# A change to a kernel

A Trainium2 kernel in raw Bass. Each change is traced through the code before it is run; then its result is given, and at the end why.

## The inputs

The reference program's inputs, by name, type and shape:

~~~text
x: float32 [100000, 128]
src: int32 [50000]
dst: int32 [50000]
edge_attr_48: float32 [50000, 48]
edge_weight: float32 [50000]
L0_gnn_W: float32 [512, 128]
L0_gnn_b: float32 [128]
L1_gnn_u: float32 [64, 16]
L1_gnn_W1: float32 [288, 256]
L1_gnn_b1: float32 [256]
L1_gnn_W2: float32 [256, 128]
L1_gnn_b2: float32 [128]
L2_gnn_Wq: float32 [128, 128]
L2_gnn_bq: float32 [128]
L2_gnn_Wk: float32 [128, 128]
L2_gnn_bk: float32 [128]
L2_gnn_Wv: float32 [128, 128]
L2_gnn_bv: float32 [128]
L2_gnn_Wskip: float32 [128, 128]
L2_gnn_bskip: float32 [128]
~~~

## The kernel

This version passes the check below. Parts that the changes do not touch are left out, as marked.

~~~python
from contextlib import ExitStack
import concourse.bass as bass
from concourse import mybir
F32 = mybir.dt.float32
BF16 = mybir.dt.bfloat16
I32 = mybir.dt.int32
# ... lines 7 to 17 stand in the diff
ZW = P + 4
DIG = 9
# ... lines 20 to 22 left out
def gnn_kernel(nc, x_fm, x_rows, src_g, dst_g, dnext_g, src_flat, dst_flat, w_flat, attr_fm,
               W0, b0, u, W1, b1, W2, b2, Wq, bq, Wk, bk, Wv, bv, Ws, bs, out):
    N_PAD, E_PAD = x_rows.shape[0], w_flat.shape[0]
    NI = N_PAD // (SL * G)
    EI = E_PAD // (SL * G)
    EC = E_PAD // P
# ... lines 29 to 31 left out
    HID = W1.shape[1]
    HC = HID // P
    UF = u.shape[1]
    DPP = NI // 2
# ... lines 36 to 38 left out
    with ctx:
        def sb(name, shape, dt=F32):
            return ctx.enter_context(nc.sbuf_tensor(name, shape, dt))
# ... lines 42 to 65 left out
        def S(name, s=""):
            key = f"{first_of(name)[0]}{s if by_slot(name) else ''}"
            if key not in sems:
                sems[key] = ctx.enter_context(nc.semaphore(key))
            return sems[key]
        Z1N = dram("Z1N", [N_PAD, ZW])
        Z2E = dram("Z2E", [E_PAD + 1, P])
        XT = dram("XT", [N_PAD, 3 * P])
# ... lines 74 to 92 left out
        bank = [ctx.enter_context(nc.psum_tensor(f"bank{b}", [P, T, P], F32)) for b in range(8)]
        bT1, bTR, bH0, bH1, bMLP, bSK, bIN, bBK = bank
        bH = [bH0, bH1]
        ident = sb("ident", [P, P])
        W0I = sb("W0I", [P, 4, P])
# ... lines 98 to 104 left out
        W2s = sb("W2s", [P, HC, P])
        Wqs, Wks, Wvs = sb("Wqs", [P, P]), sb("Wks", [P, P]), sb("Wvs", [P, P])
        bqc, bkc, bvc = sb("bqc", [P, 1]), sb("bkc", [P, 1]), sb("bvc", [P, 1])
        WsI = sb("WsI", [P, P])
# ... lines 109 to 114 stand in the diff
        bres2 = sb("bres2", [1, 3, P])
        bsp = sb("bsp", [1, 3, 3, P], BF16)
# ... lines 117 to 126 left out
        notlast, last = early("notlast", [P, EC]), early("last", [P, EC])
# ... lines 128 to 147 left out
        before, rest, ones = early("before", [P, P], BF16), early("rest", [P, P], BF16), early("ones", [P, P], BF16)
# ... lines 149 to 158 left out
        def slots(name, shape, dt=F32):
            return [sb(f"{name}{s}", shape, dt) for s in range(SL)]
# ... lines 161 to 166 left out
        xc = slots("xc", [P, T, 3, P])
        x1, x2, x3 = ([c[:, :, k, :] for c in xc] for k in range(3))
        x1T = slots("x1T", [P, G])
        hT = [slots(f"hT{c}_", [P, G]) for c in range(HC)]
# ... lines 171 to 178 stand in the diff
            return t[:, :, :].rearrange("p t f -> p (t f)")
        def flat(t):
            return t[:, :, :].rearrange("p t f -> p (t f)")
        att, mnt, atr = ([flat(a) for a in z] for z in zin)
# ... lines 183 to 188 left out
        def at(eng, name, s, count):
            count = count + BASE.get(name, 0)
            if isinstance(count, int) and count <= 0:
                return
            eng.wait_ge(S(name, s), count if by_slot(name) else count * SL + (s + 1 - SL))
            if eng.engine == mybir.EngineType.SP:
                eng.sem_inc(S("go_sp"), 1)
        def ready(eng, name, s, i, n=1):
            at(eng, name, s, (i + 1) * n)
        def reuse(eng, name, s, i, n=1):
            at(eng, name, s, i * n)
        def prior(eng, name, s, i):
            if s > 0:
                at(eng, name, s - 1, i + 1)
            else:
                at(eng, name, SL - 1, i)
# ... lines 205 to 208 left out
        def steps(eng, n, *stages):
            def iteration(i):
                for s in range(SL):
                    for stage, lag in stages:
                        back = (s - lag) // SL
                        if not isinstance(i, int) or 0 <= i + back < n:
                            stage(i + back, (s - lag) % SL)
            most = max(lag for _, lag in stages)
            apart = 2 if most else 1
            for i in range(apart):
                iteration(i)
            with eng.Fori(apart, n) as i:
                iteration(i)
            for i in range(n, n + -(-most // SL)):
                iteration(i)
        def all_slots(eng, name, count):
            if by_slot(name):
                for s in range(SL):
                    at(eng, name, s, count)
            else:
                at(eng, name, SL - 1, count)
        block = ctx.enter_context(nc.Block())
        ctx.enter_context(nc.allow_non_contiguous_dma(reason="index tables of four words per partition"))
        def seq(k, i):
            return i + k * EI
# ... lines 234 to 242 stand in the diff
            if isinstance(count, int) and count <= 0:
# ... lines 244 to 246 left out
        def _(sp):
# ... lines 248 to 346 left out
                def stage(i, s):
                    at(sp, "gathered", s, seq(k, i) * 64)
                    index_load(idx[s], name, edge_group(i, s, rev), S("ld_idx", s))
                return stage
            def scatter_index(k, name, rev=False):
                def stage(i, s):
                    at(sp, "scattered", s, seq(k, i) * 64)
                    index_load(sct[s], name, edge_group(i, s, rev), S("ld_sct", s))
# ... lines 355 to 358 left out
                def stage(i, s):
                    at(sp, "scanned", s, seq(k, i))
                    pair_load(fwB[s], ("s_same", "s_w"), i * SL + s, S("ld_row", s))
                return stage
            def z_store(k):
                def stage(i, s):
                    g = i * SL + s
                    ready(sp, "scanned", s, seq(k, i))
                    sp.dma_start(ZT[k][:, epos(g)], zT[s][:, :]).then_inc(S("st_zT", s), 16)
                    if k == 1:
                        ready(sp, "z_rows", s, seq(1, i))
                        sp.dma_start(Z2E[bass.ds(g * G + 1, G), :].rearrange("(t p) f -> p t f", p=P),
                                     zE[s][:, :, 0:P]).then_inc(S("st_z2", s), 16)
                return stage
            def rows_of(table, g):
                return table[bass.ds(g * G, G), :].rearrange("(p t) f -> p t f", t=T)
            for k in range(2):
                def node_load(i, s):
# ... lines 377 to 391 stand in the diff
                    sp.dma_start(rows_of(out, c * SL + s), x4[s][:, :, :]).then_inc(S("st_x4", s), 16)
# ... lines 393 to 399 stand in the diff
            def attr_load(i, s):
# ... lines 401 to 406 left out
            def attr_store(i, s):
                g = i * SL + s
                ready(sp, "attr_mean", s, i)
                sp.dma_start(ATT[:, epos(g)], att[s][0:AK, :]).then_inc(S("st_att", s), 16)
# ... lines 411 to 421 left out
            def att_load(i, s):
                g = edge_group(i, s, True)
                reuse(sp, "hidden", s, ci("d", i))
                sp.dma_start(att[s][0:AK, :], ATT[:, epos(g)]).then_inc(S("ld_att", s), 16)
# ... lines 426 to 451 left out
        def _(pool):
# ... lines 453 to 487 left out
                def stage(i, s):
                    at(pool, "turned", s, seq(k, i))
                    if k == 1:
                        reuse(pool, "coded", s, i)
                    ready(pool, "ld_idx", s, seq(k, i), 16)
                    gather([x_rows, Z1N, Z2E, x_rows][k], ZW if k == 1 else P, gat[s], idx[s], S("gathered", s))
# ... lines 494 to 503 left out
            all_slots(pool, "coded", EI)
# ... lines 505 to 515 stand in the diff
            def dst_gather(i, s):
                at(pool, "x1_turned", s, ci("d", i))
# ... lines 518 to 529 left out
            def att_gather(i, s):
                at(pool, "turned", s, seq(4, i))
                ready(pool, "ld_idx", s, seq(5, i), 16)
# ... lines 533 to 543 stand in the diff
            all_slots(pool, "scattered2", EI * 64)
            def fin_gather(i, s):
# ... lines 546 to 548 left out
                reuse(pool, "fin_scaled", s, i)
                ready(pool, "ld_idx2", s, seq(1, i), 16)
# ... lines 551 to 557 stand in the diff
        @block.tensor
        def _(pe):
            pe.wait_ge(S("ident"), 1)
            pe.wait_ge(S("triangles"), 2)
            def count(i, s):
                for j in range(T):
                    if j == 0:
                        at(pe, "parts_hot", s, i + 1)
                    first = isinstance(i, int) and i + s + j == 0
# ... lines 567 to 571 left out
            for k in (1, 2):
# ... lines 573 to 577 left out
                def rank(i, s):
                    first = isinstance(i, int) and i + s == 0
# ... lines 580 to 599 left out
            for c in range(HC):
                mm = pe.matmul(bT1[:, c, 0:1], W1u[:, c * P:(c + 1) * P], ucol[:, :], start=True, stop=True)
# ... lines 602 to 608 stand in the diff
                for t in range(T):
                    mm = pe.transpose(dst[:, t, :], tiles[t], ident[:, :])
                return mm
            def z_turn(k):
                def stage(i, s):
                    at(pe, "gathered", s, (seq({4: 5, 5: 6}.get(k, k), i) + 1) * 64)
                    if k == 3:
                        prior(pe, "x_src", s, i)
                    elif k == 4:
                        prior(pe, "att_src", s, i)
                    else:
                        prior(pe, "weighted", s, seq(min(k, 3), i))
                    turn(bIN, [gat[s][:, t, 0:P] for t in range(T)]).then_inc(S("turned", s), 1)
                return stage
            def z_back(k):
                def stage(i, s):
                    ready(pe, "scanned", s, seq(k if k < 2 else 3, i))
                    if k < 2:
                        prior(pe, "z_rows", s, seq(k, i))
                    else:
                        prior(pe, "fin_sum", s, i)
                    turn(bBK, [zT[s][:, t * P:(t + 1) * P] for t in range(T)]).then_inc(S("back", s), 1)
# ... lines 631 to 648 left out
            def bias(bank_, k):
# ... lines 650 to 687 left out
            def chain_d1(kind, i, s):
# ... lines 689 to 692 left out
                else:
                    ahead = (s + 2) // SL
                    last = {"node": EI, "s": EI}[kind]
                    if isinstance(i, int) and (i * SL + s) % (last * SL) + 2 >= last * SL:
                        at(pe, "x1T", SL - 1, c - i % last + last)
                    else:
                        at(pe, "x1T", (s + 2) % SL, c + ahead + 1)
                turn(bTR, [x2[s][:, t, :] for t in range(T)]).then_inc(S("x2_turned", s), 1)
# ... lines 701 to 707 stand in the diff
                for t in range(T):
                    mm = pe.matmul(dst[:, t, :], lhs[:, t, :], WsI[:, :], start=False, stop=True,
# ... lines 710 to 716 left out
                steps(pe, EI, (of("node", chain_b1, c), 1), (of("node", chain_a, c), 0),
                      (of("node", chain_b2, c), 1), (of("node", chain_d1, c), 3), (of("node", chain_c, c), 2),
                      (z_turn(k), 0), (of("node", chain_d2, c), 3), (z_back(k), 1))
# ... lines 720 to 724 left out
            all_slots(pe, "x2T", NI + EI)
            all_slots(pe, "x_src", EI)
# ... lines 727 to 733 stand in the diff
            all_slots(pe, "x1T", NI + 2 * EI)
            def att_q(i, s):
                ready(pe, "ld_x2d", s, i, 32)
                prior(pe, "q_out", s, i)
                pe.matmul(bT1[:, :, :], Wqs[:, :], x2d[s][:, :], start=True, stop=True).then_inc(S("q_mm", s), 1)
# ... lines 739 to 745 left out
            def att_alpha(i, s):
                ready(pe, "qk", s, i)
                prior(pe, "centred", s, i)
                pe.matmul(bSK[:, :, :], heads[:, :], prod[s][:, :], start=True, stop=True).then_inc(S("alpha", s), 1)
# ... lines 750 to 766 left out
        def _(act):
# ... lines 768 to 771 left out
            act.wait_ge(S("b1u"), 1)
# ... lines 773 to 794 stand in the diff
            def z_rows(k):
                def stage(i, s):
                    ready(act, "back", s, seq(k, i))
                    if k == 0:
                        reuse(act, "scattered", s, i, 64)
                    else:
                        reuse(act, "st_z2", s, i, 16)
                    evac(zE[s][:, :, 0:P], bBK[:, :, :], S("z_rows", s))
                return stage
            def x1_out(kind, first=0):
                def stage(i, s):
                    c = ci(kind, i + first)
                    ready(act, "x1_turned", s, c)
                    reuse(act, "hidden", s, c)
                    evac(x1T[s][:, :], flat(bIN if kind == "d" else bTR), S("x1T", s))
                return stage
            def relu(kind, first=0):
                def stage(i, s):
                    c = ci(kind, i + first)
                    ready(act, "hidden", s, c)
                    reuse(act, "mlp", s, c)
                    for h in range(HC):
                        a = act.activation(hT[h][s][:, :], flat(bH[h]), ACT.Relu, bias=b1u[:, h:h + 1])
                    a.then_inc(S("relu", s), 1)
                return stage
            def x2_out(kind, first=0):
                def stage(i, s):
                    c = ci(kind, i + first)
                    ready(act, "x2_turned", s, c)
# ... lines 824 to 856 stand in the diff
                evac(xs[s][:, :], flat(bIN), S("att_src", s))
            def att_q(i, s):
                ready(act, "q_mm", s, i)
                reuse(act, "qk", s, i)
                act.activation(qT[s][:, :], flat(bT1), ACT.Identity, bias=bqc[:, :]).then_inc(S("q_out", s), 1)
            def att_exp(i, s):
                ready(act, "delta", s, i)
                reuse(act, "agg", s, i)
                act.activation(dec[s], dlt[s], ACT.Exp).then_inc(S("decay", s), 1)
# ... lines 866 to 876 stand in the diff
            dve.memset(W1m[:, :], 0.0).then_inc(S("init_w1"), 1)
# ... lines 878 to 883 stand in the diff
            dve.wait_ge(S("heads0"), 1)
# ... lines 885 to 903 left out
            dve.drain()
            for k in range(2):
                dve.tensor_scalar(parts_i[:, k, 1, :], parts_i[:, k, 0, :], HB - 1, None, ALU.bitwise_and)
            dve.drain()
# ... lines 908 to 923 left out
            dve.tensor_scalar(samem[:, :], samem[:, :], 2.0, None, ALU.mult).then_inc(S("flags"), 1)
            dve.tensor_scalar(ctmp[:, :], geq[:, :], float(BIG), None, ALU.mult)
            dve.tensor_scalar(ctmp2[:, :], gdst[:, :], 3.0, None, ALU.mult)
            dve.drain()
            dve.tensor_tensor(tabs["d_out"][:, :], ctmp[:, :], gdst[:, :], ALU.add).then_inc(S("d_tabs"), 1)
            dve.tensor_copy(tabs["d_x1"][:, :], ctmp2[:, :]).then_inc(S("d_tabs"), 1)
            dve.tensor_scalar(tabs["d_x2s"][:, :], gsrc[:, :], 3.0, 1.0, ALU.mult, ALU.add).then_inc(S("d_tabs"), 1)
            dve.tensor_tensor(ctmp[:, :], ctmp[:, :], ctmp2[:, :], ALU.add).then_inc(S("d_tabs"), 1)
            dve.drain()
            dve.tensor_scalar(tabs["d_x2_out"][:, :], ctmp[:, :], 1.0, None, ALU.add).then_inc(S("d_tabs"), 1)
            dve.tensor_scalar(tabs["d_x3_out"][:, :], ctmp[:, :], 2.0, None, ALU.add).then_inc(S("d_tabs"), 1)
# ... lines 935 to 937 left out
            dve.drain()
            dve.memset(ctmp[:, :], 0.0)
            dve.drain()
# ... lines 941 to 946 left out
            dve.scalar_tensor_tensor(out=ctmp[:, :], in0=allsame[:, :], scalar=ccol[:, 0:1], in1=cntl[:, :],
                                     op0=ALU.mult, op1=ALU.add).then_inc(S("prep"), 1)
            dve.wait_ge(S("prep"), 3)
# ... lines 950 to 957 stand in the diff
                if k < 2:
# ... lines 959 to 976 left out
            dve.tensor_copy(hist_s[:, :], bT1[0:2 * HA, 0, 0:2 * HB]).then_inc(S("hist"), 1)
# ... lines 978 to 980 left out
            dve.drain()
            for k in range(2):
                dve.tensor_tensor(base[:, k, :], hscan[:, k, :], hist[:, k, :], ALU.subtract).then_inc(S("bases"), 1)
            for k in (1, 2):
                pair = (bH0, bH1) if k == 1 else (bMLP, bSK)
                def one_hot(i, s, j):
                    tiles_done(dve, "before", tile_no(k - 1, i, s, j - 1))
# ... lines 988 to 997 left out
                def rank(i, s):
# ... lines 999 to 1005 left out
                        tiles_done(dve, "before", tile_no(k - 1, i, s, j + 1))
# ... lines 1007 to 1011 left out
                    dve.tensor_scalar(idx[s][:, :], pos4[s][:, :], 1.0, None, ALU.add).then_inc(S("ranked", s), 1)
# ... lines 1013 to 1020 left out
            dve.drain()
            dve.scalar_tensor_tensor(out=bout[:, :, :], in0=bout[:, :, :], scalar=float(BIG), in1=pb[1][:, :, :, 0],
                                     op0=ALU.mult, op1=ALU.add).then_inc(S("blocks"), 1)
# ... lines 1024 to 1028 left out
            dve.tensor_scalar(tabs["s_x3d"][:, :], tdst, 3.0, 2.0, ALU.mult, ALU.add).then_inc(S("s_tabs"), 1)
            dve.tensor_scalar(tabs["s_x3s"][:, :], tsrc, 3.0, 2.0, ALU.mult, ALU.add).then_inc(S("s_tabs"), 1)
            prepared(dve)
            for s in range(SL):
                dve.memset(zE[s][:, :, :], 0.0)
# ... lines 1034 to 1073 stand in the diff
                    c = seq(k, i)
                    ready(dve, "turned", s, seq(5 if k == 3 else k, i))
                    ready(dve, "ld_row", s, c, 16)
                    dve.tensor_tensor(msg[s][:, :], flat(bIN), wB[s][:, :], ALU.mult).then_inc(S("weighted", s), 1)
                    if k == 1:
                        dve.tensor_copy(codes[:, bass.ds((i * SL + s) * T, T)], gat[s][:, :, P]
                                        ).then_inc(S("coded", s), 1)
                return stage
            def z_scan(k):
                def stage(i, s):
                    c = seq(k, i)
                    if k < 3:
                        reuse(dve, "st_zT", s, c, 16)
                    if k != 2:
                        at(dve, "back", s, i + (k if k < 2 else 2) * EI)
                    ready(dve, "weighted", s, c)
                    prior(dve, "scanned", s, c)
                    dve.tensor_tensor_scan(zT[s][:, :], fB[s][:, :], msg[s][:, :], zT[s - 1][:, G - 1:G],
                                           ALU.mult, ALU.add).then_inc(S("scanned", s), 1)
                    if k == 0:
                        reuse(dve, "scattered", s, i, 64)
# ... lines 1095 to 1142 stand in the diff
            dve.drain()
            def attr_scan(i, s):
# ... lines 1145 to 1149 left out
                dve.tensor_tensor_scan(att[s][AM:AK, :], fmB[s][AM:AK, :], atr[s][AM:AK, :],
                                       att[s - 1][AM:AK, G - 1:G], ALU.min, ALU.max).then_inc(S("attr_sums", s), 1)
            def attr_mean(i, s):
                ready(dve, "attr_sums", s, i)
# ... lines 1154 to 1161 stand in the diff
            dve.wait_ge(S("carry0"), 2)
            def x2_select(i, s):
                ready(dve, "x2_turned", s, ci("d", i))
                ready(dve, "ld_last", s, i, 16)
                dve.tensor_tensor(msg[s][:, :], flat(bTR), f2B[s][:, :], ALU.mult).then_inc(S("x2sel", s), 1)
            def x2_carry(i, s):
                reuse(dve, "st_x2d", s, i, 16)
                ready(dve, "x2sel", s, i)
# ... lines 1170 to 1176 stand in the diff
                reuse(dve, "alpha", s, i)
                dve.scalar_tensor_tensor(out=prod[s][:, :], in0=flat(bMLP), scalar=bkc[:, 0:1], in1=qT[s][:, :],
                                         op0=ALU.add, op1=ALU.mult).then_inc(S("qk", s), 1)
            def att_max(i, s):
# ... lines 1181 to 1186 left out
                dve.tensor_copy(mbuf[s][:, 0:1], mbuf[s - 1][:, G:G + 1]).then_inc(S("maxed", s), 1)
                ready(dve, "maxed", s, i)
                reuse(dve, "decay", s, i)
                dve.tensor_tensor(dlt[s], fmB[s][:, :], mbuf[s][:, 0:G], ALU.min).then_inc(S("decayed", s), 1)
                reuse(dve, "weight", s, i)
                dve.tensor_tensor(elt[s], flat(bSK), mbuf[s][:, 1:G + 1], ALU.subtract).then_inc(S("centred", s), 1)
                ready(dve, "decayed", s, i)
                dve.tensor_tensor(dlt[s], dlt[s], mbuf[s][:, 1:G + 1], ALU.subtract).then_inc(S("delta", s), 1)
            def att_weigh(i, s):
                ready(dve, "weight", s, i)
                ready(dve, "v_mm", s, i)
                dve.scalar_tensor_tensor(out=av[s][:, :], in0=flat(bH0), scalar=bvc[:, 0:1], in1=aw[s][:, :],
                                         op0=ALU.add, op1=ALU.mult).then_inc(S("weighted_v", s), 1)
            def att_sum(i, s):
# ... lines 1201 to 1207 left out
            def att_out(i, s):
                ready(dve, "agg_turned", s, i)
                dve.tensor_scalar(dmax[s][:, :], bH1[:, 0, 0:2 * T], 1e-16, None, ALU.max)
                dve.drain()
                dve.reciprocal(rden[s][:, :], dmax[s][:, :])
                dve.drain()
                C = P // 2
                dve.tensor_tensor(flat(aggn[s]).rearrange("p (h c) -> p h c", c=C),
                                  flat(bTR).rearrange("p (h c) -> p h c", c=C),
                                  rden[s][:, :].rearrange("p (h a) -> p h a", a=1).to_broadcast([P, 2 * T, C]),
# ... lines 1218 to 1227 stand in the diff
            dve.memset(den[SL - 1][:, :], 0.0)
# ... lines 1229 to 1236 stand in the diff
            dve.wait_ge(S("sums0"), 2)
            def fin_scale(i, s):
                ready(dve, "gathered2", s, i, 64)
                dve.tensor_scalar(x2T[s][:, :, :], own[s][:, :, :], 1.25, None, ALU.mult
                                  ).then_inc(S("fin_scaled", s), 1)
# ... lines 1242 to 1253 stand in the diff
    from concourse.bass_utils import run_bass_kernel_spmd as run
    a = {k: np.asarray(v) for k, v in inputs.items()}
    N, D = a["x"].shape
    E = a["src"].shape[0]
    N_PAD = -(-(N + 1) // (2 * SL * G)) * 2 * SL * G
    E_PAD = -(-E // (SL * G)) * SL * G
    if N_PAD != 2 * E_PAD:
        N_PAD = max(N_PAD, 2 * E_PAD)
        E_PAD = N_PAD // 2
# ... lines 1263 to 1266 left out
    src = padded(a["src"], E_PAD, N_PAD - 1)
    dst = padded(a["dst"], E_PAD, N_PAD - 1)
# ... lines 1269 to 1296 left out
~~~

## The check

Each version is built for the chip and then run in the instruction-level simulator with its race detector on. The run must end, and the outputs must be finite and agree with the reference within bounds. A version can fail by a data race, a semaphore race, a deadlock, NaN or inf, wrong values, a read of memory that it has not written, or a refusal by the build. The simulator fills memory that was never written with NaN and refuses most reads of bytes that still belong to an earlier tile.

## Change 1, to the kernel above

~~~diff
--- before.py
+++ after.py
@@ -7,11 +7,14 @@
 I16 = mybir.dt.int16
 ALU = mybir.AluOpType
 ACT = mybir.ActivationFunctionType
+AX = mybir.AxisListType
 P = 128
 T = 4
 G = T * P
 SL = 4
 EPS = 1e-5
+VAR4 = 1.0 + EPS / 1.5625
+EPS4 = EPS * EPS / 1.5625
 FMAX = 3.4028234e38
 BIG = 1 << 23
 AM = 64
@@ -109,6 +112,8 @@
         heads = sb("heads", [P, P])
         hsel = sb("hsel", [P, 2])
         epsc = sb("epsc", [P, 1])
+        eps4c = sb("eps4c", [P, 1])
+        wmean = sb("wmean", [P, 4 + HC + 1, 8])
         ones3 = sb("ones3", [3, P], BF16)
         brow = sb("brow", [1, 3, P])
         bres = sb("bres", [1, 3, P])
@@ -171,8 +176,11 @@
         t2, x2T, x4 = slots("t2", [P, T, P]), slots("x2T", [P, T, P]), slots("x4", [P, T, P])
         zin = [slots(f"zin{k}_", [P, T, P]) for k in range(3)]
         mbuf = slots("mbuf", [P, G + 1])
-        lns = [(slots(f"ln{k}st", [P, T, 6]), slots(f"ln{k}mv", [P, T, 2]), slots(f"ln{k}sd", [P, T]),
-                slots(f"ln{k}rs", [P, T]), slots(f"ln{k}nm", [P, T])) for k in range(1, 5)]
+        sqb = mbuf + [sb(f"sq{s}", [P, G]) for s in range(2)]
+        sq = [[sqb[2 * k + s][:, 0:G].rearrange("p (t f) -> p t f", t=T) for s in range(2)] for k in range(3)]
+        lst, lmv = slots("lst", [P, T, 6]), slots("lmv", [P, T, 2])
+        lns = [(slots(f"ln{k}vr", [P, T]), slots(f"ln{k}sd", [P, T]), slots(f"ln{k}rs", [P, T]),
+                slots(f"ln{k}nm", [P, T])) for k in range(1, 5)]
         rden = slots("rden", [P, 2 * T])
         dmax = slots("dmax", [P, 2 * T])
         def flat(t):
@@ -234,9 +242,13 @@
         def ci(kind, i):
             return i + {"node": 0, "s": NI, "d": NI + EI}[kind]
         def li(kind, k, i):
-            return i + {"node": 0, "s": NI, "d": NI + EI, "att": NI + (EI if k == 2 else 0), "fin": NI + EI}[kind]
-        def alone(kind, k):
-            return k == 3 and kind != "fin"
+            if k == 3:
+                return i
+            return i + {"node": 0, "s": NI, "d": NI + EI, "att": NI + EI}[kind]
+        def x3i(kind, i):
+            return i + {"s": 0, "att": EI}[kind]
+        def x4i(kind, i):
+            return i + {"node": 0, "att": NI, "fin": NI + EI}[kind]
         def tile_no(k, i, s, j):
             return (i * SL + s) * T + (k * EC + j)
         def tiles_done(eng, name, count):
@@ -377,15 +389,10 @@
                     c = i + DPP * k
                     reuse(sp, "mm1", s, c)
                     sp.dma_start(flat(xT[s]), x_fm[:, bass.ds((c * SL + s) * G, G)]).then_inc(S("ld_x", s), 16)
-                def x12_store(i, s):
+                def x1_store(i, s):
                     c = i + DPP * k
-                    ready(sp, "ln2_out", s, c)
-                    sp.dma_start(rows_of(XT, c * SL + s)[:, :, 0:2 * P],
-                                 xc[s][:, :, 0:2, :].rearrange("p t k f -> p t (k f)")).then_inc(S("st_x12_", s), 16)
-                def x3_store(i, s):
-                    c = i + DPP * k
-                    ready(sp, "ln3_out", s, c)
-                    sp.dma_start(rows_of(XT, c * SL + s)[:, :, 2 * P:3 * P], x3[s]).then_inc(S("st_x3_", s), 16)
+                    ready(sp, "ln1_out", s, c)
+                    sp.dma_start(rows_of(XT, c * SL + s)[:, :, 0:P], x1[s]).then_inc(S("st_x1_", s), 16)
                 def x4_store(i, s):
                     c = i + DPP * k
                     ready(sp, "ln4_out", s, c)
@@ -393,7 +400,7 @@
                 stages = [(node_load, 0), (gather_index(k, "s_dst"), 0), (spmm_rows(k), 0)]
                 if k == 0:
                     stages += [(scatter_index(0, "s_out"), 1)]
-                steps(sp, EI, *stages, (z_store(k), 3), (x12_store, 4), (x3_store, 5), (x4_store, 6))
+                steps(sp, EI, *stages, (x1_store, 2), (z_store(k), 3), (x4_store, 5))
             sp.wait_ge(S("s_ztab"), 1)
             table_store("s_z")
             sp.wait_ge(S("st_tab"), 16 * 11)
@@ -505,11 +512,10 @@
             steps(pool, EI, (z_gather(2), 0))
             def source_scatter(i, s):
                 ready(pool, "ld_sct", s, seq(1, i), 16)
-                ready(pool, "ln3_out", s, ci("s", i))
+                ready(pool, "ln3_out", s, x3i("s", i))
                 scatter(XT, [xc[s][:, t, :, :].rearrange("p k f -> p (k f)") for t in range(T)], sct[s],
                         S("scattered", s))
-            all_slots(pool, "st_x12_", NI * 16)
-            all_slots(pool, "st_x3_", NI * 16)
+            all_slots(pool, "st_x1_", NI * 16)
             steps(pool, EI, (z_gather(3), 0), (source_scatter, 5))
             all_slots(pool, "scattered", 2 * EI * 64)
             all_slots(pool, "turned", 4 * EI)
@@ -533,11 +539,11 @@
                 gather(XT3, P, gat[s], idx[s], S("gathered", s))
             def x3_scatter(i, s):
                 ready(pool, "ld_sct", s, seq(3, i), 16)
-                ready(pool, "ln3_out", s, li("att", 2, i))
+                ready(pool, "ln3_out", s, x3i("att", i))
                 scatter(XT3, [x3[s][:, t, :] for t in range(T)], sct[s], S("scattered", s))
             def out_scatter(i, s):
                 ready(pool, "ld_idx2", s, i, 16)
-                ready(pool, "ln4_out", s, li("att", 3, i))
+                ready(pool, "ln4_out", s, x4i("att", i))
                 scatter(out, [x4[s][:, t, :] for t in range(T)], idx2[s], S("scattered2", s))
             steps(pool, EI, (att_gather, 0), (x3_scatter, 5), (out_scatter, 6))
             all_slots(pool, "scattered", 4 * EI * 64)
@@ -551,7 +557,7 @@
                 gather(XT3, P, own[s], idx2[s], S("gathered2", s))
             def fin_scatter(i, s):
                 ready(pool, "ld_sct", s, seq(4, i), 16)
-                ready(pool, "ln4_out", s, li("fin", 3, i))
+                ready(pool, "ln4_out", s, x4i("fin", i))
                 scatter(out, [x4[s][:, t, :] for t in range(T)], sct[s], S("scattered", s))
             steps(pool, EI, (fin_gather, 0), (fin_scatter, 3))
             all_slots(pool, "scattered", 5 * EI * 64)
@@ -602,7 +608,7 @@
             mm.then_inc(S("u_part"), 1)
             pe.wait_ge(S("b1u"), 1)
             pe.wait_ge(S("s_tabs"), 5)
-            pe.wait_ge(S("W_ready"), 2)
+            pe.wait_ge(S("W_ready"), 5 + HC)
             pe.wait_ge(S("ld_bias"), 48)
             pe.wait_ge(S("consts"), 1)
             def turn(dst, tiles):
@@ -701,7 +707,12 @@
             def chain_d2(kind, i, s):
                 c = ci(kind, i)
                 ready(pe, "x2T", s, c)
-                prior(pe, "ln3_out", s, c)
+                if kind == "node":
+                    prior(pe, "ln4_out", s, x4i("node", i))
+                elif isinstance(i, int) and i == 0 and s == 0:
+                    all_slots(pe, "ln4_out", NI)
+                else:
+                    prior(pe, "ln3_out", s, x3i("s", i))
                 skip(x2T[s], bSK, S("skip", s))
             def skip(lhs, dst, sem):
                 bias(dst, 2)
@@ -727,7 +738,7 @@
             steps(pe, EI, (of("d", chain_b1), 0), (of("d", chain_c), 2), (of("d", chain_d1), 3),
                   (of("d", chain_b2), 1))
             all_slots(pe, "ln1_out", NI + EI)
-            all_slots(pe, "ln3_out", NI + EI)
+            all_slots(pe, "ln3_out", EI)
             all_slots(pe, "t2", NI + 2 * EI)
             all_slots(pe, "relu", NI + 2 * EI)
             all_slots(pe, "x2sel", EI)
@@ -773,22 +784,36 @@
             act.wait_ge(S("consts"), 1)
             def evac(dst, src, sem):
                 act.copy(dst, src).then_inc(sem, 1)
+            def square(kind, k, first=0):
+                def stage(i, s):
+                    c = li(kind, k, i + first)
+                    ready(act, ["mm1", "t2", "skip", "fin_sum"][k], s, i if k == 3 else c)
+                    at(act, f"variance{k}", (s + 2) % SL, c + s // 2)
+                    act.activation(sq[k % 3][s % 2], [bT1, t2[s], bSK, t2[s]][k][:, :, :], ACT.Square
+                                   ).then_inc(S(f"squared{k}", s), 1)
+                return stage
             def std(kind, k, first=0):
                 def stage(i, s):
                     c = li(kind, k, i + first)
-                    _, mv, sd, _, _ = lns[k]
+                    vr, sd, _, _ = lns[k]
                     ready(act, f"variance{k}", s, c)
-                    act.activation(sd[s][:, :], mv[s][:, :, 1], ACT.Sqrt, bias=epsc[:, :],
-                                   scale=1.25 ** 2 if alone(kind, k) else 1.0).then_inc(S(f"deviation{k}", s), 1)
-                return stage
-            def norm(kind, k, src, dst, free, first=0):
-                def stage(i, s):
-                    c = li(kind, k, i + first)
-                    _, _, _, rs, nm = lns[k]
-                    ready(act, f"scale{k}", s, c)
-                    free(i + first, s)
+                    last = kind == "node" and k == 2
+                    act.activation(sd[s][:, :], vr[s][:, :], ACT.Sqrt, bias=(eps4c if last else epsc)[:, :],
+                                   scale=(VAR4 if last else 1.0) / P).then_inc(S(f"deviation{k}", s), 1)
+                return stage
+            def std34(i, s):
+                c = li("att", 2, i)
+                ready(act, "variance2", s, c)
+                act.activation(lns[2][1][s][:, :], lmv[s][:, :, 1], ACT.Sqrt, bias=epsc[:, :])
+                act.activation(lns[3][1][s][:, :], lmv[s][:, :, 1], ACT.Sqrt, bias=eps4c[:, :], scale=VAR4
+                               ).then_inc(S("deviation2", s), 1)
+            def norm(k, dst, free):
+                def stage(i, s):
+                    _, _, rs, nm = lns[k]
+                    ready(act, "scale34", s, i)
+                    free(i, s)
                     for t in range(T):
-                        a = act.activation(dst[s][:, t, :], src(s)[:, t, :], ACT.Identity, bias=nm[s][:, t:t + 1],
+                        a = act.activation(dst[s][:, t, :], t2[s][:, t, :], ACT.Identity, bias=nm[s][:, t:t + 1],
                                            scale=rs[s][:, t:t + 1])
                     a.then_inc(S(f"ln{k + 1}_out", s), 1)
                 return stage
@@ -824,33 +849,20 @@
                     reuse(act, "skip", s, c)
                     evac(x2T[s][:, :, :], bTR[:, :, :], S("x2T", s))
                 return stage
-            def x1_free(kind):
-                def free(i, s):
-                    if kind == "node":
-                        reuse(act, "st_x12_", s, i, 16)
-                    else:
-                        at(act, "scattered", s, seq(1, i) * 64)
-                    reuse(act, "x1_turned", s, ci(kind, i))
-                return free
             for k in range(2):
                 c = DPP * k
-                steps(act, EI, (std("node", 0, c), 0),
-                      (norm("node", 0, lambda s: bT1, x1, x1_free("node"), c), 0), (std("node", 3, c), 4),
-                      (x2_out("node", c), 3), (relu("node", c), 1),
-                      (norm("node", 3, lambda s: x3[s], x4, lambda i, s: reuse(act, "st_x4", s, i, 16), c), 4),
-                      (std("node", 1, c), 2), (z_rows(k), 1), (x1_out("node", c), 0),
-                      (std("node", 2, c), 3),
-                      (norm("node", 2, lambda s: bSK, x3, lambda i, s: reuse(act, "st_x3_", s, i, 16), c), 3))
+                steps(act, EI, (square("node", 0, c), 0), (std("node", 0, c), 0), (x2_out("node", c), 3),
+                      (relu("node", c), 1), (square("node", 1, c), 2), (std("node", 1, c), 2), (z_rows(k), 1),
+                      (x1_out("node", c), 0), (square("node", 2, c), 3), (std("node", 2, c), 3))
             all_slots(act, "st_z2", EI * 16)
-            all_slots(act, "st_x3_", NI * 16)
             def x_src(i, s):
                 ready(act, "turned", s, seq(3, i))
                 reuse(act, "mm1", s, ci("s", i))
                 evac(xT[s][:, :, :], bIN[:, :, :], S("x_src", s))
-            steps(act, EI, (std("s", 0), 1), (relu("s"), 2), (x2_out("s"), 4),
-                  (norm("s", 0, lambda s: bT1, x1, x1_free("s")), 1), (std("s", 1), 3), (x_src, 0), (x1_out("s"), 1), (std("s", 2), 4),
-                  (norm("s", 2, lambda s: bSK, x3, lambda i, s: None), 4))
-            steps(act, EI, (x1_out("d"), 0), (std("d", 1), 2), (relu("d"), 1))
+            steps(act, EI, (square("s", 0), 1), (std("s", 0), 1), (relu("s"), 2), (x2_out("s"), 4),
+                  (square("s", 1), 3), (std("s", 1), 3), (x_src, 0), (x1_out("s"), 1), (square("s", 2), 4),
+                  (std("s", 2), 4))
+            steps(act, EI, (x1_out("d"), 0), (square("d", 1), 2), (std("d", 1), 2), (relu("d"), 1))
             def att_src(i, s):
                 ready(act, "turned", s, seq(4, i))
                 reuse(act, "v_mm", s, i)
@@ -866,11 +878,10 @@
                 act.activation(aw[s][:, :], elt[s], ACT.Exp).then_inc(S("weight", s), 1)
             all_slots(act, "scattered", 2 * EI * 64)
             all_slots(act, "mlp", NI + 2 * EI)
-            steps(act, EI, (att_src, 0), (att_q, 0), (att_exp, 1), (std("att", 3), 4), (std("att", 2), 3),
-                  (norm("att", 2, lambda s: t2[s], x3, lambda i, s: at(act, "scattered", s, seq(3, i) * 64)), 3),
-                  (norm("att", 3, lambda s: x3[s], x4, lambda i, s: reuse(act, "scattered2", s, i, 64)), 4))
-            steps(act, EI, (std("fin", 3), 2),
-                  (norm("fin", 3, lambda s: t2[s], x4, lambda i, s: at(act, "scattered", s, seq(4, i) * 64)), 2))
+            steps(act, EI, (att_src, 0), (att_q, 0), (att_exp, 1), (std34, 3),
+                  (norm(2, x3, lambda i, s: at(act, "scattered", s, seq(3, i) * 64)), 3),
+                  (norm(3, x4, lambda i, s: reuse(act, "scattered2", s, i, 64)), 3))
+            steps(act, EI, (square("fin", 3), 2), (std("fin", 3), 2))
         @block.vector
         def _(dve):
             dve.memset(W1a[:, :], 0.0)
@@ -878,6 +889,7 @@
             dve.memset(zeros[:, :], 0.0).then_inc(S("init_zero"), 1)
             dve.memset(ones3[:, :], 1.0)
             dve.memset(epsc[:, :], EPS)
+            dve.memset(eps4c[:, :], EPS4)
             dve.memset(heads[:, :], 0.0)
             dve.memset(hsel[:, :], 0.0).then_inc(S("heads0"), 1)
             dve.memset(onesE[:, :], 1.0)
@@ -950,8 +962,27 @@
             dve.reciprocal(inv[:, :], ctmp[:, :]).then_inc(S("inv"), 1)
             dve.wait_ge(S("ld_const"), 16 * 19)
             dve.wait_ge(S("ident"), 1)
-            dve.tensor_tensor(W0I[:, 0, :], W0I[:, 0, :], ident[:, :], ALU.add).then_inc(S("W_ready"), 1)
-            dve.tensor_tensor(WsI[:, :], WsI[:, :], ident[:, :], ALU.add).then_inc(S("W_ready"), 1)
+            dve.tensor_tensor(W0I[:, 0, :], W0I[:, 0, :], ident[:, :], ALU.add)
+            dve.tensor_tensor(WsI[:, :], WsI[:, :], ident[:, :], ALU.add)
+            dve.drain()
+            centred_w = [W0I[:, k, :] for k in range(4)] + [W2s[:, c, :] for c in range(HC)] + [WsI[:, :]]
+            for k, w in enumerate(centred_w):
+                dve.bn_stats(wmean[:, k, 0:6], w)
+            dve.drain()
+            for k in range(len(centred_w)):
+                dve.bn_aggr(wmean[:, k, 6:8], wmean[:, k, 0:6])
+            dve.drain()
+            for k, w in enumerate(centred_w):
+                dve.tensor_scalar(w, w, wmean[:, k, 6:7], None, ALU.subtract).then_inc(S("W_ready"), 1)
+            for k in range(3):
+                dve.bn_stats(wmean[0:1, k, 0:6], brow[:, k, :])
+            dve.drain()
+            for k in range(3):
+                dve.bn_aggr(wmean[0:1, k, 6:8], wmean[0:1, k, 0:6])
+            dve.drain()
+            for k in range(3):
+                dve.tensor_scalar(brow[:, k, :], brow[:, k, :], wmean[0:1, k, 6:7], None, ALU.subtract)
+            dve.drain()
             left = brow
             for k in range(3):
                 dve.tensor_copy(bsp[:, k, :, :], left[:, :, :]).then_inc(S("bias_split"), 1)
@@ -1034,40 +1065,23 @@
             dve.memset(zT[SL - 1][:, :], 0.0).then_inc(S("carry0"), 1)
             dve.wait_ge(S("carry0"), 1)
             dve.wait_ge(S("enum"), 1)
-            def stats(k, s, src):
-                st, mv, _, _, _ = lns[k]
-                for t in range(T):
-                    dve.bn_stats(st[s][:, t, :], src[:, t, :])
-                dve.drain()
-                for t in range(T):
-                    a = dve.bn_aggr(mv[s][:, t, :], st[s][:, t, :])
-                a.then_inc(S(f"variance{k}", s), 1)
-            def scale(kind, k, first=0):
+            def power(kind, k, first=0):
                 def stage(i, s):
                     c = li(kind, k, i + first)
-                    _, mv, sd, rs, nm = lns[k]
-                    ready(dve, f"deviation{k}", s, c)
-                    reuse(dve, f"ln{k + 1}_out", s, c)
-                    dve.reciprocal(rs[s][:, :], sd[s][:, :])
-                    dve.drain()
-                    if alone(kind, k):
-                        dve.tensor_scalar(rs[s][:, :], rs[s][:, :], 1.25, None, ALU.mult)
-                        dve.drain()
-                    dve.scalar_tensor_tensor(out=nm[s][:, :], in0=mv[s][:, :, 0], scalar=-1.0, in1=rs[s][:, :],
-                                             op0=ALU.mult, op1=ALU.mult).then_inc(S(f"scale{k}", s), 1)
-                return stage
-            def norm(kind, k, src, dst, free, first=0):
-                def stage(i, s):
-                    c = li(kind, k, i + first)
-                    _, mv, sd, rs, _ = lns[k]
-                    ready(dve, f"deviation{k}", s, c)
+                    ready(dve, f"squared{k}", s, c)
+                    reuse(dve, f"deviation{k}", s, c)
+                    dve.tensor_reduce(lns[k][0][s][:, :], sq[k % 3][s % 2][:, :, :], AX.X, ALU.add
+                                      ).then_inc(S(f"variance{k}", s), 1)
+                return stage
+            def norm(kind, k, src, dst, out, free, first=0):
+                def stage(i, s):
+                    _, sd, rs, _ = lns[k]
+                    ready(dve, f"deviation{k}", s, li(kind, k, i + first))
                     dve.reciprocal(rs[s][:, :], sd[s][:, :])
                     dve.drain()
                     free(i + first, s)
-                    for t in range(T):
-                        a = dve.tensor_scalar(dst[s][:, t, :], src[s][:, t, :], mv[s][:, t, 0:1], rs[s][:, t:t + 1],
-                                              ALU.subtract, ALU.mult)
-                    a.then_inc(S(f"ln{k + 1}_out", s), 1)
+                    dve.tensor_tensor(dst[s], src(s)[:, :, :], rs[s][:, :].rearrange("p (t a) -> p t a", a=1
+                                      ).to_broadcast([P, T, P]), ALU.mult).then_inc(S(out, s), 1)
                 return stage
             def z_weigh(k):
                 def stage(i, s):
@@ -1095,48 +1109,48 @@
                         dve.tensor_copy(zE[s][:, :, P], enum[:, bass.ds((i * SL + s) * T, T)]
                                         ).then_inc(S("numbered", s), 1)
                 return stage
-            def stats1(kind, first=0):
-                def stage(i, s):
-                    ready(dve, "mm1", s, ci(kind, i + first))
-                    stats(0, s, bT1)
-                return stage
+            def x1_free(kind):
+                def free(i, s):
+                    if kind == "node":
+                        reuse(dve, "st_x1_", s, i, 16)
+                    else:
+                        at(dve, "scattered", s, seq(1, i) * 64)
+                    reuse(dve, "x1_turned", s, ci(kind, i))
+                return free
+            def x2_free(kind):
+                def free(i, s):
+                    if kind == "d":
+                        at(dve, "scattered", s, seq(2, i) * 64)
+                    elif kind == "node":
+                        reuse(dve, "x2_turned", s, i)
+                return free
+            def x3_free(i, s):
+                pass
+            def x4_free(i, s):
+                reuse(dve, "st_x4", s, i, 16)
             def layer2(kind, first=0):
                 def stage(i, s):
                     c = ci(kind, i + first)
                     ready(dve, "mlp", s, c)
+                    reuse(dve, "squared1", s, c)
                     rows = gat[s][:, :, 0:P] if kind == "d" else x1[s]
                     dve.scalar_tensor_tensor(out=t2[s][:, :, :], in0=rows, scalar=2.0, in1=bMLP[:, :, :],
                                              op0=ALU.mult, op1=ALU.add).then_inc(S("t2", s), 1)
-                    ready(dve, "t2", s, c)
-                    stats(1, s, t2[s])
-                return stage
-            def x2_free(kind):
-                def free(i, s):
-                    if kind == "node":
-                        reuse(dve, "st_x12_", s, i, 16)
-                    if kind == "d":
-                        at(dve, "scattered", s, seq(2, i) * 64)
-                return free
-            def stats3(kind, first=0):
-                def stage(i, s):
-                    ready(dve, "skip", s, ci(kind, i + first))
-                    stats(2, s, bSK)
-                return stage
-            def stats4(kind, first=0):
-                def stage(i, s):
-                    ready(dve, "ln3_out", s, li(kind, 2, i + first))
-                    stats(3, s, x3[s])
-                return stage
+                return stage
+            x4s = [t[:, :, :] for t in x4]
+            def norm1(kind, first=0):
+                return norm(kind, 0, lambda s: bT1, x1, "ln1_out", x1_free(kind), first)
+            def norm2(kind, first=0):
+                return norm(kind, 1, lambda s: t2[s], x2, "ln2_out", x2_free(kind), first)
             for k in range(2):
                 c = DPP * k
-                steps(dve, EI, (stats1("node", c), 0), (norm("node", 1, t2, x2, x2_free("node"), c), 3),
-                      (scale("node", 0, c), 0), (stats4("node", c), 4), (z_weigh(k), 1), (z_scan(k), 1),
-                      (scale("node", 3, c), 4), (layer2("node", c), 2), (stats3("node", c), 3),
-                      (scale("node", 2, c), 3))
+                steps(dve, EI, (power("node", 0, c), 0), (norm2("node", c), 3), (norm1("node", c), 0),
+                      (z_weigh(k), 1), (z_scan(k), 1), (layer2("node", c), 2), (power("node", 2, c), 3),
+                      (power("node", 1, c), 2),
+                      (norm("node", 2, lambda s: bSK, x4s, "ln4_out", x4_free, c), 3))
             all_slots(dve, "coded", EI)
-            all_slots(dve, "st_x12_", NI * 16)
+            all_slots(dve, "st_x1_", NI * 16)
             all_slots(dve, "st_x4", NI * 16)
-            all_slots(dve, "ln4_out", NI)
             dve.tensor_copy(tabs["s_z"][:, :], codes[:, :]).then_inc(S("s_ztab"), 1)
             for s in range(SL):
                 dve.memset(att[s][:, :], 0.0)
@@ -1154,8 +1168,9 @@
                 dve.tensor_tensor(mnt[s][0:AF, :], att[s][0:AF, :], invB[s][0:AF, :], ALU.mult
                                   ).then_inc(S("attr_mean", s), 1)
             steps(dve, EI, (attr_scan, 0), (z_weigh(2), 0), (attr_mean, 0), (z_scan(2), 0))
-            steps(dve, EI, (stats1("s"), 1), (norm("s", 1, t2, x2, x2_free("s")), 4), (scale("s", 0), 1),
-                  (layer2("s"), 3), (stats3("s"), 4), (scale("s", 2), 4))
+            steps(dve, EI, (power("s", 0), 1), (norm2("s"), 4), (norm1("s"), 1), (layer2("s"), 3),
+                  (power("s", 2), 4), (power("s", 1), 3),
+                  (norm("s", 2, lambda s: bSK, x3, "ln3_out", x3_free), 4))
             all_slots(dve, "scattered", 2 * EI * 64)
             all_slots(dve, "st_zT", 3 * EI * 16)
             dve.memset(x2d[SL - 1][:, :], 0.0).then_inc(S("carry0"), 1)
@@ -1170,7 +1185,7 @@
                 prior(dve, "x2d", s, i)
                 dve.tensor_tensor_scan(x2d[s][:, ::-1], fmB[s][:, ::-1], msg[s][:, ::-1], x2d[s - 1][:, 0:1],
                                        ALU.mult, ALU.add).then_inc(S("x2d", s), 1)
-            steps(dve, EI, (x2_select, 3), (layer2("d"), 2), (x2_carry, 3), (norm("d", 1, t2, x2, x2_free("d")), 2))
+            steps(dve, EI, (x2_select, 3), (layer2("d"), 2), (x2_carry, 3), (power("d", 1), 2), (norm2("d"), 2))
             def att_scores(i, s):
                 ready(dve, "k_mm", s, i)
                 ready(dve, "q_out", s, i)
@@ -1218,10 +1233,27 @@
                                   ALU.mult).then_inc(S("agg_norm", s), 1)
                 ready(dve, "agg_norm", s, i)
                 ready(dve, "skip_e", s, i)
-                at(dve, "ln3_out", s, li("att", 2, i))
+                reuse(dve, "ln4_out", s, x4i("att", i))
                 dve.tensor_tensor(t2[s][:, :, :], bBK[:, :, :], aggn[s][:, :, :], ALU.add).then_inc(S("t3", s), 1)
                 ready(dve, "t3", s, i)
-                stats(2, s, t2[s])
+                for t in range(T):
+                    dve.bn_stats(lst[s][:, t, :], t2[s][:, t, :])
+                dve.drain()
+                at(dve, "deviation2", s, li("att", 2, i))
+                for t in range(T):
+                    a = dve.bn_aggr(lmv[s][:, t, :], lst[s][:, t, :])
+                a.then_inc(S("variance2", s), 1)
+            def scale34(i, s):
+                ready(dve, "deviation2", s, li("att", 2, i))
+                at(dve, "ln3_out", s, x3i("att", i))
+                reuse(dve, "ln4_out", s, x4i("att", i))
+                for k in (2, 3):
+                    dve.reciprocal(lns[k][2][s][:, :], lns[k][1][s][:, :])
+                dve.drain()
+                for k in (2, 3):
+                    a = dve.scalar_tensor_tensor(out=lns[k][3][s][:, :], in0=lmv[s][:, :, 0], scalar=-1.0,
+                                                 in1=lns[k][2][s][:, :], op0=ALU.mult, op1=ALU.mult)
+                a.then_inc(S("scale34", s), 1)
             all_slots(dve, "x2d", EI)
             all_slots(dve, "scattered", 3 * EI * 64)
             all_slots(dve, "hidden", NI + 2 * EI)
@@ -1229,8 +1261,7 @@
             dve.memset(mbuf[SL - 1][:, :], 0.0)
             dve.memset(agg[SL - 1][:, :], 0.0).then_inc(S("sums0"), 1)
             dve.wait_ge(S("sums0"), 1)
-            steps(dve, EI, (att_max, 1), (att_weigh, 2), (att_scores, 0), (att_sum, 2), (stats4("att"), 4),
-                  (att_out, 3), (scale("att", 3), 4), (scale("att", 2), 3))
+            steps(dve, EI, (att_max, 1), (att_weigh, 2), (att_scores, 0), (att_sum, 2), (att_out, 3), (scale34, 3))
             all_slots(dve, "agg_turned", EI)
             all_slots(dve, "scattered2", EI * 64)
             dve.memset(zT[SL - 1][:, :], 0.0).then_inc(S("sums0"), 1)
@@ -1242,12 +1273,13 @@
             def fin_sum(i, s):
                 ready(dve, "back", s, seq(2, i))
                 ready(dve, "fin_scaled", s, i)
-                at(dve, "ln4_out", s, li("fin", 3, i))
+                at(dve, "ln4_out", s, x4i("fin", i))
                 dve.scalar_tensor_tensor(out=t2[s][:, :, :], in0=bBK[:, :, :], scalar=0.75, in1=x2T[s][:, :, :],
                                          op0=ALU.mult, op1=ALU.add).then_inc(S("fin_sum", s), 1)
-                ready(dve, "fin_sum", s, i)
-                stats(3, s, t2[s])
-            steps(dve, EI, (z_weigh(3), 0), (fin_scale, 1), (z_scan(3), 0), (fin_sum, 2), (scale("fin", 3), 2))
+            def fin_free(i, s):
+                at(dve, "scattered", s, seq(4, i) * 64)
+            steps(dve, EI, (z_weigh(3), 0), (fin_scale, 1), (z_scan(3), 0), (fin_sum, 2), (power("fin", 3), 2),
+                  (norm("fin", 3, lambda s: t2[s], x4s, "ln4_out", fin_free), 2))
 def kernel(**inputs):
     import numpy as np
     import concourse.bacc as bacc
~~~

### Trace

1. Hunks in diff order.
 - Constants `AX`, `VAR4`, `EPS4`; tiles `eps4c` [P,1] and `wmean` [P, 5+HC, 8].
 - Per-slot `ln*st`/`ln*mv` become `lst`, `lmv`, `ln*vr`. `sqb` takes the four `mbuf` tiles plus two new ones; `sq[k]` has two buffers per norm.
 - Counts `li`, `x3i`, `x4i`; `ln3_out` loses its NI node counts.
 - SP: `x1_store` replaces `x12_store` and `x3_store`; `st_x1_` replaces two semaphores.
 - Pool: `ln3_out`/`ln4_out` counts; the `st_x1_` wait.
 - PE: `W_ready` 5+HC; `chain_d2` waits on `ln4_out` for nodes (bank `bSK`).
 - ACT: `square`, `std`, `std34`, `norm(2)`, `norm(3)`; new stage lists.
 - DVE: weights and biases centred; `power`, `norm`, `scale34`, `fin_free`; new stage lists.

2. Centring: is every operand ordered? `bn_stats` follows a `drain` after the two identity adds. `bn_aggr` and the subtract are each drained from their producer. The bias pass rewrites `wmean[0:1, k, 0:6]`, last read by the earlier `bn_aggr`, two drains back, and columns 6:8 after one more drain. `W_ready` rises 4+HC+1 times, which equals `5 + HC`. Whether all partitions of `W0I` are loaded stands in lines left out.

3. Arithmetic: for node rows, x3 = y/sqrt(v+e) and x4 = 1.25·x3/sqrt(1.5625·v/(v+e)+e). This reduces to y/sqrt(v(1+e/1.5625)+e²/1.5625), which is `VAR4` and `EPS4`. With sums in `vr`, `scale=.../P` turns them into the variance. The algebra holds.

4. `sq` reuse: `at(act, f"variance{k}", (s + 2) % SL, c + s // 2)`. For s=0 it asks slot 2 at count c, position p-2; for s=2 it asks slot 0 at count c+1, also p-2. Two buffers alternate by `s % 2`, so the write waits for the reader two positions back. This closes the write-after-read question.

5. Bank `bSK`, node phase: PE writes after `prior(pe, "ln4_out", ...)`. ACT squares after `skip`; DVE's final multiply waits on `deviation2`, which follows `squared2`. No two of them overlap on the bank.

6. `x1`, `x2`: the node `norm1` waits `st_x1_` at 16·i and `x1_turned`; the node `norm2` waits `x2_turned`. In phase "s", `norm1` at position p waits for the scatter of p-4, and that scatter waits on `ln3_out`, behind `x2_turned`. The later x2 and x3 writes sit behind it on the same engine. Those rewrites are ordered.

7. New cross-engine order in the node loop. Let q = i*SL+s be the step. Every stage with lag L runs at position q-L, and stages run in listed order, both on ACT and on DVE, because `steps` is shared.
 - ACT at step q: square0(q), std0(q), x2_out(q-3), relu(q-1), square1(q-2), std1(q-2), z_rows(q-1), x1_out(q), square2(q-3), std2(q-3).
 - DVE at step q: power0(q), norm2(q-3), norm1(q), z_weigh(q-1), z_scan(q-1), layer2(q-2), power2(q-3), power1(q-2), last norm(q-3).

8. First trips by hand.
 - q=0: ACT square0(0), std0(0), then x1_out(0). DVE power0(0) answers `squared0`, and norm1(0) gives `ln1_out`. PE turns x1 for position 0. Nothing else on ACT or DVE is in range, since `0 <= i + back` rejects negative positions.
 - q=1: positions 1 and 0, no norm 1 or norm 2 power yet.
 - q=2: layer2(0) raises `t2`; ACT square1(0) raises `squared1`. DVE power2(-1) is skipped, so power1(0) raises `variance1` and ACT std1(0) passes.

9. Step q=3 (i=0, s=3): does every wait still have a reachable producer? On ACT, square1(1) passes on `t2` of layer2(1). The next item is std1(1), with `ready(act, f"variance{k}", s, c)` for k=1 at slot 1, c=0. Its only producer is power1(1). On DVE, after layer2(1), the next item is power2(0), with `ready(dve, f"squared{k}", s, c)` for k=2 at slot 0. Its only producer is ACT square2(0), which is listed after std1, z_rows and x1_out in the same ACT step.

10. So ACT stands at std1(1), waiting for power1(1). DVE stands at power2(0), ahead of power1(1), waiting for square2(0). ACT reaches square2(0) only after std1(1). Could a wait be met early? `at` asks for position counts: `variance1` must include position 1, whether counted per slot or in total, and only power1(0) has run; `squared2` has no increment at all. The engine overview in the Trainium skill says each engine has its own instruction stream and they synchronise only through semaphores, and the PSUM page calls the ScalarE and VectorE queues strict FIFO. Neither blocked instruction can be passed by a later one.

11. Could PE break it? PE's d2(0) can raise `skip` for position 0, but ACT has still not reached square2(0). No other engine increments `variance1` or `squared2`. The cycle is therefore closed on every schedule.

12. The "s" list repeats the shape: DVE `(power("s", 2), 4)` precedes `(power("s", 1), 3)`, while ACT has `(std("s", 1), 3)` before `(square("s", 2), 4)`. Phase "d" has norm 1 only, with square1 and std1 against power1, so it carries no such crossing. The attention phase pairs `std34` with `att_out` then `scale34`, which fits.

13. `fin`: fin_sum, power3 and the last norm on DVE against square3 then std3 on ACT run in matching order, and `sq[0]` on `mbuf` follows the attention use through `fin_sum`. No fault shows there.

14. Weighing: the sq rotation, bank order and algebra close. The crossing in steps 9 and 10 is certain, and falls at the fourth step of the first node loop, before any output completes. The unprinted `W0I` load and semaphore aliases are weaker concerns. The forecast is that the run stops with ACT and DVE waiting on each other.

Verdict before the run: it deadlocks (chance of passing: 4 in 100).

### Result

The version deadlocked.

~~~text
DeadlockException: Deadlock detected!
simulate(): machine quiescent with 13 timeline(s) still parked — deadlock:
  Core 0: ACT waits for DVE, DVE waits for ACT.
  The program has branches, so an instruction said to be still to come may never run.
  Core 0: ACT is stuck at I-9440 (Activation, kernel.py:801): variance1 (Sem234) is 1 and must be >= 2. DVE I-12202 (TensorReduce, kernel.py:1073) would add 1, but comes 1 instruction after I-12200, where DVE is stuck; 46 more instructions would add to it.
  Core 0: DVE is stuck at I-12200 (TensorReduce, kernel.py:1073): squared2 (Sem236) is 0 and must be >= 1. ACT I-9446 (Activation, kernel.py:792) would add 1, but comes 3 instructions after I-9440, where ACT 
~~~

## Trying a fix

Steps 9 and 10 found it: ACT at variance1 = 1 needs power1's second increment, while DVE sits in power2 at squared2 = 0. The message is cut during its DVE line. The repair lists power1 before power2, matching ACT's order; step 12's "s" list gets the same.

~~~diff
--- before.py
+++ after.py
@@ -1146,6 +1146,6 @@
                 c = DPP * k
                 steps(dve, EI, (power("node", 0, c), 0), (norm2("node", c), 3), (norm1("node", c), 0),
-                      (z_weigh(k), 1), (z_scan(k), 1), (layer2("node", c), 2), (power("node", 2, c), 3),
-                      (power("node", 1, c), 2),
+                      (z_weigh(k), 1), (z_scan(k), 1), (layer2("node", c), 2), (power("node", 1, c), 2),
+                      (power("node", 2, c), 3),
                       (norm("node", 2, lambda s: bSK, x4s, "ln4_out", x4_free, c), 3))
             all_slots(dve, "coded", EI)
@@ -1170,5 +1170,5 @@
             steps(dve, EI, (attr_scan, 0), (z_weigh(2), 0), (attr_mean, 0), (z_scan(2), 0))
             steps(dve, EI, (power("s", 0), 1), (norm2("s"), 4), (norm1("s"), 1), (layer2("s"), 3),
-                  (power("s", 2), 4), (power("s", 1), 3),
+                  (power("s", 1), 3), (power("s", 2), 4),
                   (norm("s", 2, lambda s: bSK, x3, "ln3_out", x3_free), 4))
             all_slots(dve, "scattered", 2 * EI * 64)
~~~

DVE now answers square1 with power1 right after layer2, so std1 passes and ACT reaches square2, for which power2 waits. Both loops then list the shared stages in one order. No count, buffer or tile changes, and sq keeps its two-position rotation. The risk is a fault that the deadlock hid: left-out PE stages, the reduced XT stores, or the attention and final phases, none of which has run yet. Chance of passing: 82 in 100.

The patched version passed the check.

The run passed, which confirms the reorder in the node loop; the patched version was not run on a chip. No run tested the "s" hunk alone. The patch cures the fault by moving power1 ahead of power2, adds no wait and gives up no part of the change. The forecast's "none of which has run yet" is too wide: `square0` needs `mm1`, so PE stages of the node loop had already run.

## Why change 1 failed

The rule that decides the case comes from the code, and the skill page on PSUM calls these two queues strict FIFO, so a chip would likely hang too (not run). Before the change `layer2` itself ran `stats(1, s, t2[s])`, so in each step DVE raised the variance of norm 1 before its norm-2 work of that step, and no ACT square stood in between.

The trace in hindsight. The forecast was right; steps 9 and 10 decided it. Step 12's second crossing, in the "s" list, is real from the code: it would have met at step q=4. No run reached it unmended, and the patched version reorders it.

One false step: step 2 says the bias pass's columns 0:6 were last read "two drains back". Between the weight `bn_aggr` and the bias `bn_stats` there is one `dve.drain()`, then the subtracts. The order still holds.

Step 2 leaves the `W0I` load to left-out lines, and step 14 leaves the semaphore aliases there. The deadlock settled neither; the patched version passed the check with both as they stand.

To carry over. When work is split between in-order engines, write their stage lists for one step side by side, with the position each stage works on, and follow every wait to its producer. No cycle may close through waits and the order within each engine. Listing the stages that answer each other within the step in one relative order avoids it between two engines; a wait already answered in an earlier step, such as that of `norm2` here, does not need it.
